# A change to a kernel

A Trainium2 kernel in Tile for eight cores. Each change is traced through the code before it is run; then its result is given, and at the end why.

## The inputs

From the reference program:

~~~python
kernel_name = 'mk_seq_postln_d2_jaxref_r8_8f603c'
~~~

The reference program's inputs, by name, type and shape, before any split over the cores:

~~~text
L0_attn_hidden_states: bfloat16 [16, 256, 128]
L0_attn_q_a: bfloat16 [16, 128, 64]
L0_attn_q_b: bfloat16 [16, 64, 8]
L0_attn_k_a: bfloat16 [16, 128, 64]
L0_attn_k_b: bfloat16 [16, 64, 8]
L0_attn_v_w: bfloat16 [128, 128]
L0_attn_v_b: bfloat16 [128]
L0_attn_o_w: bfloat16 [128, 128]
L0_attn_o_b: bfloat16 [128]
L0_ffn_w1_w: bfloat16 [512, 128]
L0_ffn_w1_s: bfloat16 [512]
L0_ffn_w2_w: bfloat16 [512, 128]
L0_ffn_w2_s: bfloat16 [512]
L0_ffn_h1_w: bfloat16 [512, 512]
L0_ffn_h1_s: bfloat16 [512]
L0_ffn_h2_w: bfloat16 [512, 512]
L0_ffn_h2_s: bfloat16 [512]
L0_ffn_w3_w: bfloat16 [128, 512]
L0_ffn_w3_s: bfloat16 [128]
L1_attn_W_qkv: bfloat16 [128, 384]
L1_attn_b_qkv: bfloat16 [384]
L1_attn_W_out: bfloat16 [128, 128]
L1_attn_b_out: bfloat16 [128]
L1_ffn_gate_W: bfloat16 [8, 128]
L1_ffn_gate_b: bfloat16 [8]
L1_ffn_wi_W: bfloat16 [512, 128]
L1_ffn_wi_b: bfloat16 [512]
L1_ffn_wo_W: bfloat16 [128, 512]
L1_ffn_wo_b: bfloat16 [128]
L1_ffn_lora_A: bfloat16 [8, 4, 128]
L1_ffn_lora_B: bfloat16 [8, 512, 4]
~~~

## The kernel

This version passes the check below.

~~~python
from contextlib import ExitStack
from concourse import bass, mybir
from concourse.masks import make_identity
F32 = mybir.dt.float32
BF = mybir.dt.bfloat16
I32 = mybir.dt.int32
ACT = mybir.ActivationFunctionType
ALU = mybir.AluOpType
AX = mybir.AxisListType
H = 16
P = 128
def input_shard_spec():
    return {"L0_attn_hidden_states": (("core_a", "core_b", "hbm"), None, None)}
def kernel(tc, ins, outs):
    nc = tc.nc
    out = outs[0]
    g = {k: v for k, v in ins.items()}
    nosync = mybir.DependencyInfo(mybir.DependencyClass.NoSync, mybir.DependencyReason.DATA)
    def after(a, b):
        if b is None:
            return
        tc.add_manual_dep(a.ins, b.ins.name, nosync, reason="issue order")
    with ExitStack() as es:
        const = es.enter_context(tc.sbuf_pool(name="const", bufs=1))
        ps = es.enter_context(tc.psum_pool(name="ps", bufs=3))
        wk = es.enter_context(tc.sbuf_pool(name="wk", bufs=2))
        mode = {"safe": False}
        def ms_tile(shape, dt, name):
            if mode["safe"]:
                return ps.tile(shape, dt, name=name, tag="sc", bufs=2)
            return ps.tile(shape, dt, name=name, tag="ms")
        def po_tile():
            if mode["safe"]:
                return ps.tile([P, 2, H, 9], F32, name="po", tag="sc", bufs=2)
            return ps.tile([P, 2, H, 9], F32, name="po", tag="po", bufs=1)
        def wt(shape, dt, name, tag=None, bufs=2):
            tag = tag or name
            if mode["safe"]:
                return wk.tile(shape, dt, name=name, tag="f_" + tag.replace("km1", "km0"), bufs=1)
            return wk.tile(shape, dt, name=name, tag=tag, bufs=bufs)
        def sc_tile(shape, dt, name):
            return ps.tile(shape, dt, name=name, tag="sc", bufs=2)
        x = g["L0_attn_hidden_states"]
        xf = x[:, :, :].rearrange("s t d -> (s t) d")
        xt = const.tile([P, 4, P], BF, name="xtok")
        nc.scalar.dma_start(out=xt[:], in_=xf.rearrange("(i p) d -> p i d", p=P))
        def a_load(nm):
            t = const.tile([P, 1, 1024], BF, name=nm + "aT")
            v = g[f"L0_attn_{nm}_a"][:, :, :].rearrange("h (c par) r -> (h c) (par r)", par=2)
            nc.sync.dma_start_transpose(out=t[:], in_=v)
            return t
        aT = {"k": a_load("k"), "q": a_load("q")}
        bn = const.tile([32, 512], BF, name="bn")
        nc.gpsimd.dma_start(out=bn[16:32, :], in_=g["L0_attn_k_b"][:, :, :].rearrange("h r e -> h (r e)"))
        nc.gpsimd.dma_start(out=bn[0:16, :], in_=g["L0_attn_q_b"][:, :, :].rearrange("h r e -> h (r e)"))
        vwn = const.tile([P, P], BF, name="vwn")
        nc.scalar.dma_start(out=vwn[:], in_=g["L0_attn_v_w"][:, :])
        def load_T(name, rows, cols):
            nb = cols // 128
            t = const.tile([P, nb, rows], BF, name=name + "_T")
            nc.sync.dma_start_transpose(out=t[:], in_=g[name][:, :])
            return t
        def bload(name, n):
            t = const.tile([P, n], BF, name=name + "_b")
            nc.gpsimd.dma_start(out=t[:], in_=g[name][:].partition_broadcast(P))
            return t
        def sload(shape, src, name):
            t = const.tile(shape, BF, name=name)
            nc.sync.dma_start(out=t[:], in_=src)
            return t
        w1T = load_T("L0_ffn_w1_w", 512, 128)
        w2T = load_T("L0_ffn_w2_w", 512, 128)
        h1T = load_T("L0_ffn_h1_w", 512, 512)
        owT = load_T("L0_attn_o_w", 128, 128)
        h2T = load_T("L0_ffn_h2_w", 512, 512)
        w3T = load_T("L0_ffn_w3_w", 128, 512)
        vb0 = sload([P, 1], g["L0_attn_v_b"][:].rearrange("(p o) -> p o", o=1), "vb0")
        ob0 = sload([1, P], g["L0_attn_o_b"][:].rearrange("(o n) -> o n", o=1), "ob0")
        wqkv = sload([P, 384], g["L1_attn_W_qkv"][:, :], "wqkv")
        bq1 = sload([P, 3], g["L1_attn_b_qkv"][:].rearrange("(c p) -> p c", p=P), "bq1")
        wout = sload([P, P], g["L1_attn_W_out"][:, :], "wout")
        bo1 = sload([1, P], g["L1_attn_b_out"][:].rearrange("(o n) -> o n", o=1), "bo1")
        bwo = sload([1, P], g["L1_ffn_wo_b"][:].rearrange("(o n) -> o n", o=1), "bwo")
        wiT = load_T("L1_ffn_wi_W", 512, 128)
        woT = load_T("L1_ffn_wo_W", 128, 512)
        gw = sload([8, P], g["L1_ffn_gate_W"][:, :], "gw")
        la = sload([32, P], g["L1_ffn_lora_A"][:, :, :].rearrange("e r d -> (e r) d"), "la")
        lbn = sload([8, 512, 4], g["L1_ffn_lora_B"][:, :, :], "lbn")
        wib = sload([8, 512], g["L1_ffn_wi_b"][:].partition_broadcast(8), "wib")
        ident = const.tile([P, P], BF, name="ident")
        make_identity(nc, ident[:])
        warm = const.tile([P, 1], F32, name="warm")
        nc.vector.memset(warm[:], 0.0)
        nc.scalar.activation(out=warm[:], in_=warm[:], func=ACT.Exp)
        w1s = bload("L0_ffn_w1_s", 512)
        w2s = bload("L0_ffn_w2_s", 512)
        h1s = bload("L0_ffn_h1_s", 512)
        h2s = bload("L0_ffn_h2_s", 512)
        w3s = bload("L0_ffn_w3_s", 128)
        gbias = bload("L1_ffn_gate_b", 8)
        mask = const.tile([P, H], F32, name="mask")
        nc.vector.tensor_reduce(out=mask[:], in_=ident[:].rearrange("p (h e) -> p h e", h=H), axis=AX.X, op=ALU.add)
        mhalf = const.tile([P, 2], F32, name="mhalf")
        nc.vector.memset(mhalf[:], -0.5)
        ones = const.tile([P, P], BF, name="ones")
        nc.vector.memset(ones[:], 1.0)
        vaug = {}
        for l in range(2):
            for s in range(2):
                t = const.tile([P, 2, H, 9], BF, name=f"vaug{l}{s}")
                nc.gpsimd.memset(t[:], 1.0)
                vaug[l, s] = t
        def dtransp(o, i):
            v = i.rearrange("p (c par) -> p par c", par=2)
            for par in range(2):
                nc.tensor.transpose(out=o[64 * par:64 * par + 64, :], in_=v[:, par, :], identity=ident[:])
        b2 = const.tile([P, 32, 2, 8], BF, name="b2")
        nc.vector.memset(b2[:], 0.0)
        pb = ms_tile([P, 8, 32], BF, "pb")
        for e in range(8):
            src = bn[:].rearrange("h (r e) -> h e r", e=8)[:, e, :]
            for par in range(2):
                nc.tensor.transpose(out=pb[64 * par:64 * par + 64, e, :], in_=src, identity=ident[0:32, 0:32])
        for par in range(2):
            r = slice(64 * par, 64 * par + 64)
            nc.vector.tensor_copy(out=b2[r, :, par, :], in_=pb[r].rearrange("r e c -> r c e"))
        wfold = {nm: const.tile([P, P], BF, name=nm + "fold") for nm in "kq"}
        def fold(nm, eng):
            pw = sc_tile([64, H, 2, 8], F32, "pw")
            off = 16 if nm == "k" else 0
            for h in range(H):
                nc.tensor.matmul(out=pw[:, h], lhsT=aT[nm][:, 0, h * 64:h * 64 + 64], rhs=b2[:, off + h],
                                 start=True, stop=True)
            for par in range(2):
                eng(out=wfold[nm][64 * par:64 * par + 64, :].rearrange("c (h e) -> c h e", h=H), in_=pw[:, :, par, :])
        fold("k", nc.vector.tensor_copy)
        xT = const.tile([P, 512], BF, name="xT0")
        for s in range(2):
            px = ms_tile([P, 2, P], BF, "px")
            for i in range(2):
                dtransp(px[:, i, :], xt[:, 2 * s + i, :])
            (nc.vector.tensor_copy if s == 0 else nc.scalar.copy)(
                out=xT[:, 256 * s:256 * s + 256], in_=px[:].rearrange("p i t -> p (i t)"))
            if s == 0:
                fold("q", nc.scalar.copy)
        vwT = const.tile([P, P], BF, name="vwT")
        def prep_v():
            pvw = ms_tile([P, P], BF, "pvw")
            dtransp(pvw[:], vwn[:])
            nc.scalar.copy(out=vwT[:], in_=pvw[:])
        bq1f = const.tile([P, 3], F32, name="bq1f")
        isE = float(1.0 / (128.0 ** 0.5))
        am = {}
        for s in range(2):
            am[s] = const.tile([P, 2, P], BF, name=f"am{s}")
        LB = const.tile([P, 512], BF, name="LB")
        GA = const.tile([P, 40], BF, name="GA")
        ewt = const.tile([P, 8], F32, name="ewt")
        crow = {}
        fin = {s: const.tile([P, 2, P], BF, name=f"fin{s}") for s in range(2)}
        every = {s: const.tile([P, 8, 2 * P], BF, name=f"every{s}") for s in range(2)}
        pin = {}
        def const_row(name, b, vcol=None, w=None, vscale=1.0, pe=None, dve=None):
            t = const.tile([P, P], BF, name=name)
            nc.gpsimd.memset(t[:], 0.0)
            if vcol is None:
                after(nc.vector.tensor_copy(out=t[0:1, :], in_=b[:]), dve)
            else:
                pr = ms_tile([1, P], F32, "pr")
                after(nc.tensor.matmul(out=pr[:], lhsT=vcol, rhs=w, start=True, stop=True), pe)
                after(nc.vector.scalar_tensor_tensor(out=t[0:1, :], in0=pr[:], scalar=vscale, in1=b[:],
                                                     op0=ALU.mult, op1=ALU.add), dve)
            crow[name] = t
        def scale_w(wT, nb, n, sc_, behind):
            i = nc.vector.tensor_tensor(out=wT[:], in0=wT[:], in1=sc_[:].unsqueeze(1).to_broadcast([P, nb, n]),
                                        op=ALU.mult)
            after(i, behind)
            return i
        def prep_l0():
            i = scale_w(w1T, 1, 512, w1s, pin["qkv01"])
            i = scale_w(w2T, 1, 512, w2s, i)
            scale_w(h1T, 4, 512, h1s, i)
        def prep_l0b():
            const_row("c0", ob0, vb0[:], owT[:, 0, :], pe=pin["pv"], dve=pin["y00"])
            i = scale_w(h2T, 4, 512, h2s, pin["y00"])
            scale_w(w3T, 4, 128, w3s, i)
        def prep_l1():
            pe, dve = pin["pe"], pin["dve"]
            after(nc.vector.tensor_copy(out=bq1f[:], in_=bq1[:]), dve)
            const_row("c1", bo1, bq1[:, 2:3], wout[:], isE, pe=pe, dve=dve)
            const_row("cwo", bwo, dve=dve)
            pg = ms_tile([P, 40], BF, "pg")
            after(nc.tensor.transpose(out=pg[:, 0:8], in_=gw[:], identity=ident[0:8, 0:8]), pe)
            after(nc.tensor.transpose(out=pg[:, 8:40], in_=la[:], identity=ident[0:32, 0:32]), pe)
            nc.vector.tensor_copy(out=GA[:, 0:8], in_=pg[:, 0:8])
            nc.vector.tensor_copy(out=GA[:, 8:40].rearrange("p (r e) -> p r e", r=4),
                                  in_=pg[:, 8:40].rearrange("p (e r) -> p r e", r=4))
            nc.gpsimd.memset(LB[:], 0.0)
            after(nc.gpsimd.tensor_copy(out=LB[32:40, :], in_=wib[:]), pin["pool"])
            pl = ms_tile([32, 512], F32, "plb")
            for r in range(4):
                sel = const.tile([8, 32], BF, name=f"sel{r}")
                nc.gpsimd.memset(sel[:], 0.0)
                nc.gpsimd.tensor_copy(out=sel[:, r * 8:(r + 1) * 8], in_=ident[0:8, 0:8])
                after(nc.tensor.matmul(out=pl[:], lhsT=sel[:], rhs=lbn[:, :, r], start=(r == 0), stop=(r == 3)), pe)
            nc.vector.tensor_copy(out=LB[0:32, :], in_=pl[:])
            for e in range(8):
                nc.gpsimd.memset(ewt[:, e:e + 1], float(8 - e))
            for s in range(2):
                nc.gpsimd.memset(am[s][:], 0.0)
        def even_odd(xTs):
            return xTs.rearrange("d (p b) -> d b p", b=2)
        def qkv(l, s, xTs, fast=False):
            q = wt([P, 256], BF, "qT", tag=f"qT{s}")
            km = wt([P, H, 256], BF, "km", tag=f"km{s}", bufs=1)
            wq = wfold["q"][:] if l == 0 else wqkv[:, 0:128]
            wkk = wfold["k"][:] if l == 0 else wqkv[:, 128:256]
            wv = vwT[:] if l == 0 else wqkv[:, 256:384]
            xq = xTs if l == 0 else even_odd(xTs)
            pk = ms_tile([P, 256], F32, "pk")
            pq = ms_tile([P, 256], F32, "pq")
            nc.tensor.matmul(out=pk[:], lhsT=wkk, rhs=xTs, start=True, stop=True)
            nc.tensor.matmul(out=pq[:] if l == 0 else pq[:].rearrange("p (b t) -> p b t", b=2), lhsT=wq, rhs=xq,
                             start=True, stop=True)
            k = wt([P, 256], BF, "kT", tag=f"kT{s}")
            if l == 0:
                nc.vector.tensor_copy(out=k[:], in_=pk[:])
                (nc.scalar.copy if fast else nc.vector.tensor_copy)(out=q[:], in_=pq[:])
            else:
                nc.vector.tensor_scalar_add(k[:], pk[:], bq1f[:, 1:2])
                nc.vector.tensor_scalar_add(q[:], pq[:], bq1f[:, 0:1])
            for h in range(H):
                nc.vector.tensor_scalar_mul(km[:, h, :], k[:], mask[:, h:h + 1])
                if fast and h == 3:
                    prep_v()
            pv = ms_tile([P, 2, P], F32, "pvv")
            for b in range(2):
                nc.tensor.matmul(out=pv[:, b, :], lhsT=xTs[:, b * P:(b + 1) * P], rhs=wv, start=True, stop=True)
            va = vaug[l, s]
            vo = va[:, :, :, 0:8]
            vi = pv[:].rearrange("p b (h e) -> p b h e", h=H)
            for b in range(2):
                if l == 0:
                    pin["qkv01"] = nc.vector.tensor_copy(out=vo[:, b], in_=vi[:, b])
                else:
                    nc.vector.tensor_scalar_mul(vo[:, b], vi[:, b], isE)
            return q, km, va
        SC = {0: float(1.0 / (8.0 ** 0.5)), 1: 1.0}
        def attn(l, s, qkm, res):
            q, km, va = qkm
            po = po_tile()
            w = 384 if l == 0 else 512
            for c in range(8):
                sc = sc_tile([P, 2, 512], F32, "sc")
                pr = wt([P, 2, 512], BF, "pr", tag="prob", bufs=6)
                for b in range(2):
                    h = 2 * c + b
                    nc.tensor.matmul(out=sc[:, b, 0:256], lhsT=km[:, h, 0:128], rhs=q[:], start=True, stop=True)
                    if l == 0:
                        nc.tensor.matmul(out=sc[:, b, 256:384], lhsT=km[:, h, 128:256], rhs=q[:, 128:256],
                                         start=True, stop=True)
                    else:
                        nc.tensor.matmul(out=sc[:, b, 256:512], lhsT=km[:, h, 128:256], rhs=q[:],
                                         start=True, stop=True)
                ex = nc.scalar.activation(out=pr[:, :, 0:w], in_=sc[:, :, 0:w], func=ACT.Exp, scale=SC[l])
                if "exp_after" in pin:
                    after(ex, pin.pop("exp_after"))
                pin["last_exp"] = ex
                if l == 0:
                    dg = pr[:].rearrange("p b (u t) -> p b u t", u=4)[:, :, 0:3:2, :]
                    nc.gpsimd.affine_select(out=dg, in_=dg, pattern=[[0, 2], [0, 2], [1, 128]],
                                            compare_op=ALU.is_ge, fill=0.0, base=0, channel_multiplier=-1)
                for b in range(2):
                    h = 2 * c + b
                    if l == 0:
                        nc.tensor.matmul(out=po[:, 0, h, :], lhsT=pr[:, b, 0:128], rhs=va[:, 0, h, :],
                                         start=True, stop=True)
                        nc.tensor.matmul(out=po[:, 1, h, :], lhsT=pr[:, b, 128:256], rhs=va[:, 0, h, :],
                                         start=True, stop=False)
                        pin["pv"] = nc.tensor.matmul(out=po[:, 1, h, :], lhsT=pr[:, b, 256:384], rhs=va[:, 1, h, :],
                                                     start=False, stop=True)
                    else:
                        for qb in range(2):
                            for kb in range(2):
                                o = kb * 256 + qb * 128
                                nc.tensor.matmul(out=po[:, qb, h, :], lhsT=pr[:, b, o:o + 128], rhs=va[:, kb, h, :],
                                                 start=(kb == 0), stop=(kb == 1))
                yield
            res.append(normalize(l, s, po, True))
        def normalize(l, s, po, checked):
            rec = wt([P, 2, H], F32, "rec", tag="rec")
            nc.vector.reciprocal(out=rec[:], in_=po[:, :, :, 8])
            y = wt([P, 2, P], BF, "y", tag="y")
            for qb in range(2):
                pin[f"y{l}{s}"] = nc.vector.tensor_tensor(
                    out=y[:, qb, :].rearrange("p (h e) -> p h e", h=H), in0=po[:, qb, :, 0:8],
                                        in1=rec[:, qb, :].unsqueeze(2).to_broadcast([P, H, 8]), op=ALU.mult)
            if checked:
                ok = okt[s]
                lo = wt([P, 2 * H], F32, "lo", tag="lo")
                r = rec[:].rearrange("p b h -> p (b h)")
                nc.vector.tensor_scalar(out=lo[:], in0=r, scalar1=1e25, scalar2=None, op0=ALU.is_le)
                nc.vector.scalar_tensor_tensor(out=ok[:, l, :], in0=r, scalar=1e-27, in1=lo[:],
                                               op0=ALU.is_ge, op1=ALU.mult)
            return y
        okt = {s: const.tile([P, 2, 2 * H], BF, name=f"okt{s}") for s in range(2)}
        def attn_safe(l, s, qkm):
            q, km, va = qkm
            po = po_tile()
            for h in range(H):
                for qb in range(2):
                    pss = ms_tile([P, 256], F32, "pss")
                    nc.tensor.matmul(out=pss[:], lhsT=q[:, qb * P:(qb + 1) * P], rhs=km[:, h, :],
                                     start=True, stop=True)
                    sb = wt([P, 256], F32, "sb", tag="sb")
                    nc.vector.tensor_copy(out=sb[:], in_=pss[:])
                    if l == 0:
                        nc.gpsimd.affine_select(out=sb[:], in_=sb[:], pattern=[[-1, 256]], compare_op=ALU.is_ge,
                                                fill=-3.0e38, base=qb * P, channel_multiplier=1)
                    mx = wt([P, 1], F32, "smx", tag="smx")
                    nc.vector.tensor_reduce(out=mx[:], in_=sb[:], axis=AX.X, op=ALU.max)
                    nc.vector.tensor_scalar_mul(mx[:], mx[:], -SC[l])
                    pr = wt([P, 256], BF, "spr", tag="spr")
                    nc.scalar.activation(out=pr[:], in_=sb[:], func=ACT.Exp, scale=SC[l], bias=mx[:])
                    pt = ms_tile([P, 2, P], BF, "spt")
                    for kb in range(2):
                        nc.tensor.transpose(out=pt[:, kb, :], in_=pr[:, kb * P:(kb + 1) * P], identity=ident[:])
                    pT = wt([P, 2, P], BF, "spT", tag="spT")
                    nc.vector.tensor_copy(out=pT[:], in_=pt[:])
                    for kb in range(2):
                        nc.tensor.matmul(out=po[:, qb, h, :], lhsT=pT[:, kb, :], rhs=va[:, kb, h, :],
                                         start=(kb == 0), stop=(kb == 1))
            return normalize(l, s, po, False)
        def transp(y, tag):
            pt = ms_tile([P, 2, P], BF, "ptr")
            for b in range(2):
                nc.tensor.transpose(out=pt[:, b, :], in_=y[:, b, :], identity=ident[:])
            o = wt([P, 256], BF, "oT", tag=tag)
            nc.vector.tensor_copy(out=o[:], in_=pt[:].rearrange("p b t -> p (b t)"))
            return o
        def resid(pp, res_tok=None, res_T=None, cr=None):
            if res_tok is not None:
                nc.tensor.matmul(out=pp[:], lhsT=ident[:], rhs=res_tok, start=True, stop=False)
            else:
                for b in range(2):
                    nc.tensor.matmul(out=pp[:, b, :], lhsT=res_T[:, b, :], rhs=ident[:], start=(b == 0), stop=False)
            if cr is not None:
                nc.tensor.matmul(out=pp[:], lhsT=ones[:], rhs=cr[:].unsqueeze(1).to_broadcast([P, 2, P]),
                                 start=False, stop=False)
        def ln(pp, xn):
            st = wt([P, 2, 6], F32, "st", tag="st")
            mv = wt([P, 2, 2], F32, "mv", tag="mv")
            for b in range(2):
                nc.vector.bn_stats(out=st[:, b, :], in_=pp[:, b, :])
                nc.vector.bn_aggr(out=mv[:, b, :], in_=st[:, b, :])
            ve = wt([P, 2], F32, "ve", tag="ve")
            nc.vector.tensor_scalar_add(ve[:], mv[:, :, 1], 1e-5)
            rs = wt([P, 2], F32, "rs", tag="rs")
            i = nc.gpsimd.tensor_tensor(out=rs[:], in0=ve[:], in1=mhalf[:], op=ALU.pow)
            pin["pool"] = i
            for b in range(2):
                pin["dve"] = nc.vector.tensor_scalar(out=xn[:, b, :], in0=pp[:, b, :], scalar1=mv[:, b, 0:1],
                                                     scalar2=rs[:, b:b + 1], op0=ALU.subtract, op1=ALU.mult)
            return i
        def proj_ln(y, w, cr, xn, res_tok=None, res_T=None):
            pp = ms_tile([P, 2, P], F32, "pp")
            resid(pp, res_tok, res_T, cr)
            yT = transp(y, "yT")
            for b in range(2):
                pin["pe"] = nc.tensor.matmul(out=pp[:, b, :], lhsT=yT[:, b * P:(b + 1) * P], rhs=w,
                                             start=False, stop=(b == 1))
            return ln(pp, xn)
        def ffn0(xTs, res, xn, s, fast):
            h = wt([P, 4, 256], BF, "h0", tag="h0")
            for hf in range(2):
                u1 = ms_tile([P, 2, 256], F32, "u1")
                u2 = ms_tile([P, 2, 256], F32, "u2")
                for m in range(2):
                    mt = hf * 2 + m
                    nc.tensor.matmul(out=u1[:, m, :], lhsT=w1T[:, 0, mt * P:(mt + 1) * P], rhs=xTs, start=True, stop=True)
                for m in range(2):
                    mt = hf * 2 + m
                    nc.tensor.matmul(out=u2[:, m, :], lhsT=w2T[:, 0, mt * P:(mt + 1) * P], rhs=xTs, start=True, stop=True)
                th = wt([P, 2, 256], F32, "th", tag="th")
                t = nc.scalar.activation(out=th[:], in_=u1[:], func=ACT.Tanh, scale=0.5)
                if fast and s == 0 and hf == 0:
                    pin["tanh0"] = t
                v = wt([P, 2, 256], F32, "v", tag="v")
                nc.vector.scalar_tensor_tensor(out=v[:], in0=th[:], scalar=1.0, in1=u2[:], op0=ALU.add, op1=ALU.mult)
                nc.vector.scalar_tensor_tensor(out=h[:, 2 * hf:2 * hf + 2, :], in0=v[:], scalar=0.5, in1=u1[:],
                                               op0=ALU.mult, op1=ALU.mult)
            for wT, tg in ((h1T, "h1"), (h2T, "h2")):
                hn = wt([P, 4, 256], BF, name=tg, tag=tg)
                for hf in range(2):
                    u = ms_tile([P, 2, 256], F32, "u")
                    for m in range(2):
                        mt = hf * 2 + m
                        for kt in range(4):
                            nc.tensor.matmul(out=u[:, m, :], lhsT=wT[:, kt, mt * P:(mt + 1) * P], rhs=h[:, kt, :],
                                             start=(kt == 0), stop=(kt == 3))
                    ge = nc.scalar.activation(out=hn[:, 2 * hf:2 * hf + 2, :], in_=u[:], func=ACT.Gelu)
                    if fast:
                        if "gelu_after" in pin:
                            after(ge, pin.pop("gelu_after"))
                        pin["last_gelu"] = ge
                h = hn
            pp = ms_tile([P, 2, P], F32, "pp")
            resid(pp, res)
            for b in range(2):
                for kt in range(4):
                    nc.tensor.matmul(out=pp[:, b, :], lhsT=h[:, kt, b * P:(b + 1) * P], rhs=w3T[:, kt, :],
                                     start=False, stop=(b == 1 and kt == 3))
            return ln(pp, xn)
        def ffn1(s, xTs, res, xn):
            pl = ms_tile([P, 2, 40], F32, "plg")
            for b in range(2):
                nc.tensor.matmul(out=pl[:, b, :], lhsT=xTs[:, b * P:(b + 1) * P], rhs=GA[:], start=True, stop=True)
            lg = wt([P, 2, 8], F32, "lg", tag="lg")
            nc.vector.tensor_tensor(out=lg[:], in0=pl[:, :, 0:8], in1=gbias[:].unsqueeze(1).to_broadcast([P, 2, 8]), op=ALU.add)
            mx = wt([P, 2], F32, "mx", tag="mx")
            nc.vector.tensor_reduce(out=mx[:], in_=lg[:], axis=AX.X, op=ALU.max)
            eq = wt([P, 2, 8], F32, "eq", tag="eq")
            nc.vector.tensor_tensor(out=eq[:], in0=lg[:], in1=mx[:].unsqueeze(2).to_broadcast([P, 2, 8]), op=ALU.is_ge)
            nc.vector.tensor_tensor(out=eq[:], in0=eq[:], in1=ewt[:].unsqueeze(1).to_broadcast([P, 2, 8]), op=ALU.mult)
            m2 = wt([P, 2], F32, "m2", tag="m2")
            nc.vector.tensor_reduce(out=m2[:], in_=eq[:], axis=AX.X, op=ALU.max)
            a = am[s]
            nc.vector.tensor_tensor(out=a[:, :, 32:40], in0=eq[:], in1=m2[:].unsqueeze(2).to_broadcast([P, 2, 8]), op=ALU.is_equal)
            for b in range(2):
                nc.vector.tensor_tensor(out=a[:, b, 0:32].rearrange("p (r e) -> p r e", r=4),
                                        in0=pl[:, b, 8:40].rearrange("p (r e) -> p r e", r=4),
                                        in1=a[:, b, 32:40].unsqueeze(1).to_broadcast([P, 4, 8]), op=ALU.mult)
            aT_ = transp(a, "aT")
            h = wt([P, 4, 256], BF, "hr", tag="hr")
            for hf in range(2):
                u = ms_tile([P, 2, 256], F32, "u")
                for m in range(2):
                    ms_ = slice((hf * 2 + m) * P, (hf * 2 + m + 1) * P)
                    nc.tensor.matmul(out=u[:, m, :], lhsT=wiT[:, 0, ms_], rhs=xTs, start=True, stop=False)
                    nc.tensor.matmul(out=u[:, m, :], lhsT=LB[:, ms_], rhs=aT_[:], start=False, stop=True)
                if hf == 0 or s == 0:
                    nc.vector.tensor_scalar_max(h[:, 2 * hf:2 * hf + 2, :], u[:], 0.0)
                else:
                    nc.scalar.activation(out=h[:, 2 * hf:2 * hf + 2, :], in_=u[:], func=ACT.Relu)
            pp = ms_tile([P, 2, P], F32, "pp")
            resid(pp, res, None, crow["cwo"])
            for b in range(2):
                for kt in range(4):
                    nc.tensor.matmul(out=pp[:, b, :], lhsT=h[:, kt, b * P:(b + 1) * P], rhs=woT[:, kt, :],
                                     start=False, stop=(b == 1 and kt == 3))
            return ln(pp, xn)
        def xs(s):
            return xT[:, s * 256:(s + 1) * 256]
        def run(gen, at=None):
            for n, _ in enumerate(gen):
                if at and n in at:
                    at[n]()
        def post0(s, y, fast=True):
            x1 = wt([P, 2, P], BF, "x1", tag=f"x1{s}")
            p = proj_ln(y, owT[:, 0, :], crow["c0"], x1, res_tok=xt[:, 2 * s:2 * s + 2, :])
            x1T = transp(x1, f"xTa{s}")
            x2 = wt([P, 2, P], BF, "x2", tag=f"x2{s}")
            ffn0(x1T[:], x1[:], x2, s, fast)
            return transp(x2, f"xTb{s}"), p
        def post1(s, y, x2T):
            x3 = wt([P, 2, P], BF, "x3", tag=f"x3{s}")
            proj_ln(y, wout[:], crow["c1"], x3, res_T=even_odd(x2T[:]))
            x3T = transp(x3, f"xTc{s}")
            return ffn1(s, x3T[:], x3[:], fin[s])
        def guard(s):
            pk = ms_tile([1, 2 * 2 * H], F32, "pok")
            nc.tensor.matmul(out=pk[:], lhsT=ones[:, 0:1], rhs=okt[s][:].rearrange("p l r -> p (l r)"),
                             start=True, stop=True)
            cf = wt([1, 1], F32, "cf", tag="cf")
            nc.vector.tensor_reduce(out=cf[:], in_=pk[:], axis=AX.X, op=ALU.add)
            ci = wt([1, 1], I32, "ci", tag="ci")
            nc.vector.tensor_copy(out=ci[:], in_=cf[:])
            good = nc.values_load(ci[0:1, 0:1], engines=[mybir.EngineType.PE, mybir.EngineType.Activation,
                                                         mybir.EngineType.DVE, mybir.EngineType.Pool],
                                  min_val=0, max_val=P * 4 * H)
            mode["safe"] = True
            with tc.If(good < P * 4 * H):
                q0 = qkv(0, s, xs(s))
                y = attn_safe(0, s, q0)
                x2T, _ = post0(s, y, False)
                q1 = qkv(1, s, x2T[:])
                y = attn_safe(1, s, q1)
                post1(s, y, x2T)
            mode["safe"] = False
        of = out[:, :, :].rearrange("(r s) (p b) d -> s p r (b d)", s=2, b=2)
        def send(s, first):
            with tc.collective(replica_groups=[list(range(8))], shared_outs=[every[s][:]], sems=1) as cc:
                after(cc_sig(cc), first)
                inc = cc.remote_dma_broadcast_einops(every[s][:], fin[s][:].rearrange("p b d -> p (b d)"),
                                                     remote_sem=cc.sems[0], repeat="R p f -> S p R f")
                cc.wait_inc(cc.sems[0], inc, acquire=[every[s][:]])
            for k in range(2):
                eng = nc.sync if k == 0 else nc.scalar
                eng.dma_start(out=of[s][:, 4 * k:4 * k + 4], in_=every[s][:, 4 * k:4 * k + 4, :])
        class cc_sig:
            def __init__(self, cc):
                self.ins = cc.barrier_signals[0]
        q00 = qkv(0, 0, xs(0), fast=True)
        ys = {}
        box = {}
        def q01():
            box["q"] = qkv(0, 1, xs(1))
        r = []
        run(attn(0, 0, q00, r), {1: q01, 4: prep_l0})
        prep_l0b()
        run(attn(0, 1, box["q"], r))
        pin["gelu_after"] = pin["last_exp"]
        x2T0, p0 = post0(0, r[0])
        after(pin["last_gelu"], pin["tanh0"])
        x2T1, p1 = post0(1, r[1])
        prep_l1()
        pin["exp_after"] = pin["last_gelu"]
        r = []
        q10 = qkv(1, 0, x2T0[:])
        run(attn(1, 0, q10, r))
        q11 = qkv(1, 1, x2T1[:])
        run(attn(1, 1, q11, r))
        z0 = post1(0, r[0], x2T0)
        guard(0)
        send(0, p1)
        z1 = post1(1, r[1], x2T1)
        guard(1)
        send(1, z0)
~~~

## The check

Each version is built for the chip and then run in the instruction-level simulator with its race detector on. The run must end, and the outputs must be finite and agree with the reference within bounds. A version can fail by a data race, a semaphore race, a deadlock, NaN or inf, wrong values, a read of memory that it has not written, or a refusal by the build. The simulator fills memory that was never written with NaN and refuses most reads of bytes that still belong to an earlier tile. Tile gives a tile its slot at its first write; tiles of one tag take their slots in the order in which the code first writes them, while other ready work may be reordered; a deadlock over slots is found when the kernel is built. The race detector takes semaphore waits and drains, with what follows from them, as order. Queue order serves between TensorE's matmuls and transposes, except in the row-tile case below; on another engine it does not order a compute instruction's write after an earlier compute instruction's read, whatever the distance. It also counts as data races, when nothing orders them, two engines on one PSUM bank and 32-partition quadrant, reads included; two matmuls from different row tiles of one tiling mode into one bank and quadrant; and two Pool instructions in which different Q7 cores both read or both write the same 16 partitions, the cores being counted from each operand's start partition. A wait on an engine's compute instruction covers its earlier compute instructions. Most reads of SBUF or PSUM bytes last written under another tensor's name are refused, padding included.

## Change 1, to the kernel above

~~~diff
--- before.py
+++ after.py
@@ -22,7 +22,7 @@
         tc.add_manual_dep(a.ins, b.ins.name, nosync, reason="issue order")
     with ExitStack() as es:
         const = es.enter_context(tc.sbuf_pool(name="const", bufs=1))
-        ps = es.enter_context(tc.psum_pool(name="ps", bufs=3))
+        ps = es.enter_context(tc.psum_pool(name="ps", bufs=4))
         wk = es.enter_context(tc.sbuf_pool(name="wk", bufs=2))
         mode = {"safe": False}
         def ms_tile(shape, dt, name):
@@ -32,7 +32,7 @@
         def po_tile():
             if mode["safe"]:
                 return ps.tile([P, 2, H, 9], F32, name="po", tag="sc", bufs=2)
-            return ps.tile([P, 2, H, 9], F32, name="po", tag="po", bufs=1)
+            return ps.tile([P, 2, H, 9], F32, name="po", tag="ms")
         def wt(shape, dt, name, tag=None, bufs=2):
             tag = tag or name
             if mode["safe"]:
@@ -43,6 +43,9 @@
         x = g["L0_attn_hidden_states"]
         xf = x[:, :, :].rearrange("s t d -> (s t) d")
         xt = const.tile([P, 4, P], BF, name="xtok")
+        bn = {nm: const.tile([H, 512], BF, name=f"bn{nm}") for nm in "kq"}
+        for nm in "kq":
+            nc.scalar.dma_start(out=bn[nm][:], in_=g[f"L0_attn_{nm}_b"][:, :, :].rearrange("h r e -> h (r e)"))
         nc.scalar.dma_start(out=xt[:], in_=xf.rearrange("(i p) d -> p i d", p=P))
         def a_load(nm):
             t = const.tile([P, 1, 1024], BF, name=nm + "aT")
@@ -50,11 +53,8 @@
             nc.sync.dma_start_transpose(out=t[:], in_=v)
             return t
         aT = {"k": a_load("k"), "q": a_load("q")}
-        bn = const.tile([32, 512], BF, name="bn")
-        nc.gpsimd.dma_start(out=bn[16:32, :], in_=g["L0_attn_k_b"][:, :, :].rearrange("h r e -> h (r e)"))
-        nc.gpsimd.dma_start(out=bn[0:16, :], in_=g["L0_attn_q_b"][:, :, :].rearrange("h r e -> h (r e)"))
         vwn = const.tile([P, P], BF, name="vwn")
-        nc.scalar.dma_start(out=vwn[:], in_=g["L0_attn_v_w"][:, :])
+        nc.sync.dma_start(out=vwn[:], in_=g["L0_attn_v_w"][:, :])
         def load_T(name, rows, cols):
             nb = cols // 128
             t = const.tile([P, nb, rows], BF, name=name + "_T")
@@ -97,7 +97,8 @@
         h1s = bload("L0_ffn_h1_s", 512)
         h2s = bload("L0_ffn_h2_s", 512)
         w3s = bload("L0_ffn_w3_s", 128)
-        gbias = bload("L1_ffn_gate_b", 8)
+        gbr = const.tile([1, 8], BF, name="gbr")
+        nc.gpsimd.dma_start(out=gbr[:], in_=g["L1_ffn_gate_b"][:].rearrange("(o n) -> o n", o=1))
         mask = const.tile([P, H], F32, name="mask")
         nc.vector.tensor_reduce(out=mask[:], in_=ident[:].rearrange("p (h e) -> p h e", h=H), axis=AX.X, op=ALU.add)
         mhalf = const.tile([P, 2], F32, name="mhalf")
@@ -114,36 +115,38 @@
             v = i.rearrange("p (c par) -> p par c", par=2)
             for par in range(2):
                 nc.tensor.transpose(out=o[64 * par:64 * par + 64, :], in_=v[:, par, :], identity=ident[:])
-        b2 = const.tile([P, 32, 2, 8], BF, name="b2")
-        nc.vector.memset(b2[:], 0.0)
-        pb = ms_tile([P, 8, 32], BF, "pb")
-        for e in range(8):
-            src = bn[:].rearrange("h (r e) -> h e r", e=8)[:, e, :]
+        wfold = {nm: const.tile([P, P], BF, name=nm + "fold") for nm in "kq"}
+        b2 = {nm: const.tile([P, H, 2, 8], BF, name="b2" + nm) for nm in "kq"}
+        def prep_b(nm):
+            nc.vector.memset(b2[nm][:], 0.0)
+            pb = ms_tile([P, 8, H], BF, "pb")
+            for e in range(8):
+                src = bn[nm][:].rearrange("h (r e) -> h e r", e=8)[:, e, :]
+                for par in range(2):
+                    nc.tensor.transpose(out=pb[64 * par:64 * par + 64, e, :], in_=src, identity=ident[0:H, 0:H])
             for par in range(2):
-                nc.tensor.transpose(out=pb[64 * par:64 * par + 64, e, :], in_=src, identity=ident[0:32, 0:32])
-        for par in range(2):
-            r = slice(64 * par, 64 * par + 64)
-            nc.vector.tensor_copy(out=b2[r, :, par, :], in_=pb[r].rearrange("r e c -> r c e"))
-        wfold = {nm: const.tile([P, P], BF, name=nm + "fold") for nm in "kq"}
-        def fold(nm, eng):
+                r = slice(64 * par, 64 * par + 64)
+                (nc.vector.tensor_copy if par == 0 else nc.scalar.copy)(
+                    out=b2[nm][r, :, par, :], in_=pb[r].rearrange("r e c -> r c e"))
+        def fold(nm):
             pw = sc_tile([64, H, 2, 8], F32, "pw")
-            off = 16 if nm == "k" else 0
             for h in range(H):
-                nc.tensor.matmul(out=pw[:, h], lhsT=aT[nm][:, 0, h * 64:h * 64 + 64], rhs=b2[:, off + h],
+                nc.tensor.matmul(out=pw[:, h], lhsT=aT[nm][:, 0, h * 64:h * 64 + 64], rhs=b2[nm][:, h],
                                  start=True, stop=True)
             for par in range(2):
-                eng(out=wfold[nm][64 * par:64 * par + 64, :].rearrange("c (h e) -> c h e", h=H), in_=pw[:, :, par, :])
-        fold("k", nc.vector.tensor_copy)
+                (nc.vector.tensor_copy if par == 0 else nc.scalar.copy)(
+                    out=wfold[nm][64 * par:64 * par + 64, :].rearrange("c (h e) -> c h e", h=H), in_=pw[:, :, par, :])
         xT = const.tile([P, 512], BF, name="xT0")
-        for s in range(2):
+        def prep_x(s):
             px = ms_tile([P, 2, P], BF, "px")
             for i in range(2):
                 dtransp(px[:, i, :], xt[:, 2 * s + i, :])
             (nc.vector.tensor_copy if s == 0 else nc.scalar.copy)(
                 out=xT[:, 256 * s:256 * s + 256], in_=px[:].rearrange("p i t -> p (i t)"))
-            if s == 0:
-                fold("q", nc.scalar.copy)
         vwT = const.tile([P, P], BF, name="vwT")
+        prep_b("k")
+        fold("k")
+        prep_x(0)
         def prep_v():
             pvw = ms_tile([P, P], BF, "pvw")
             dtransp(pvw[:], vwn[:])
@@ -155,6 +158,7 @@
             am[s] = const.tile([P, 2, P], BF, name=f"am{s}")
         LB = const.tile([P, 512], BF, name="LB")
         GA = const.tile([P, 40], BF, name="GA")
+        GB = const.tile([P, 40], BF, name="GB")
         ewt = const.tile([P, 8], F32, name="ewt")
         crow = {}
         fin = {s: const.tile([P, 2, P], BF, name=f"fin{s}") for s in range(2)}
@@ -185,7 +189,7 @@
             i = scale_w(h2T, 4, 512, h2s, pin["y00"])
             scale_w(w3T, 4, 128, w3s, i)
         def prep_l1():
-            pe, dve = pin["pe"], pin["dve"]
+            pe, dve = pin["pv"], pin["y01"]
             after(nc.vector.tensor_copy(out=bq1f[:], in_=bq1[:]), dve)
             const_row("c1", bo1, bq1[:, 2:3], wout[:], isE, pe=pe, dve=dve)
             const_row("cwo", bwo, dve=dve)
@@ -195,6 +199,8 @@
             nc.vector.tensor_copy(out=GA[:, 0:8], in_=pg[:, 0:8])
             nc.vector.tensor_copy(out=GA[:, 8:40].rearrange("p (r e) -> p r e", r=4),
                                   in_=pg[:, 8:40].rearrange("p (e r) -> p r e", r=4))
+            nc.gpsimd.memset(GB[:], 0.0)
+            after(nc.vector.tensor_copy(out=GB[0:1, 0:8], in_=gbr[:]), dve)
             nc.gpsimd.memset(LB[:], 0.0)
             after(nc.gpsimd.tensor_copy(out=LB[32:40, :], in_=wib[:]), pin["pool"])
             pl = ms_tile([32, 512], F32, "plb")
@@ -217,22 +223,33 @@
             wkk = wfold["k"][:] if l == 0 else wqkv[:, 128:256]
             wv = vwT[:] if l == 0 else wqkv[:, 256:384]
             xq = xTs if l == 0 else even_odd(xTs)
+            k = wt([P, 256], BF, "kT", tag=f"kT{s}")
             pk = ms_tile([P, 256], F32, "pk")
+            nc.tensor.matmul(out=pk[:], lhsT=wkk, rhs=xTs, start=True, stop=True)
+            if l == 0:
+                nc.vector.tensor_copy(out=k[:], in_=pk[:])
+            else:
+                nc.vector.tensor_scalar_add(k[:], pk[:], bq1f[:, 1:2])
+            if fast:
+                prep_b("q")
+                fold("q")
             pq = ms_tile([P, 256], F32, "pq")
-            nc.tensor.matmul(out=pk[:], lhsT=wkk, rhs=xTs, start=True, stop=True)
             nc.tensor.matmul(out=pq[:] if l == 0 else pq[:].rearrange("p (b t) -> p b t", b=2), lhsT=wq, rhs=xq,
                              start=True, stop=True)
-            k = wt([P, 256], BF, "kT", tag=f"kT{s}")
             if l == 0:
-                nc.vector.tensor_copy(out=k[:], in_=pk[:])
                 (nc.scalar.copy if fast else nc.vector.tensor_copy)(out=q[:], in_=pq[:])
             else:
-                nc.vector.tensor_scalar_add(k[:], pk[:], bq1f[:, 1:2])
                 nc.vector.tensor_scalar_add(q[:], pq[:], bq1f[:, 0:1])
-            for h in range(H):
-                nc.vector.tensor_scalar_mul(km[:, h, :], k[:], mask[:, h:h + 1])
-                if fast and h == 3:
-                    prep_v()
+            def kmask(h, eng=nc.vector):
+                eng.tensor_scalar_mul(km[:, h, :], k[:], mask[:, h:h + 1])
+            for h in range(4):
+                kmask(h)
+            if l == 1 and not mode["safe"]:
+                for h in range(8, H):
+                    kmask(h, nc.gpsimd)
+            if fast:
+                prep_v()
+                prep_x(1)
             pv = ms_tile([P, 2, P], F32, "pvv")
             for b in range(2):
                 nc.tensor.matmul(out=pv[:, b, :], lhsT=xTs[:, b * P:(b + 1) * P], rhs=wv, start=True, stop=True)
@@ -244,6 +261,8 @@
                     pin["qkv01"] = nc.vector.tensor_copy(out=vo[:, b], in_=vi[:, b])
                 else:
                     nc.vector.tensor_scalar_mul(vo[:, b], vi[:, b], isE)
+            for h in range(4, 8 if l == 1 and not mode["safe"] else H):
+                kmask(h)
             return q, km, va
         SC = {0: float(1.0 / (8.0 ** 0.5)), 1: 1.0}
         def attn(l, s, qkm, res):
@@ -370,11 +389,19 @@
                 pin["pe"] = nc.tensor.matmul(out=pp[:, b, :], lhsT=yT[:, b * P:(b + 1) * P], rhs=w,
                                              start=False, stop=(b == 1))
             return ln(pp, xn)
+        def u_tile(small):
+            if small:
+                return ms_tile([P, 2, 256], F32, "u")[:]
+            return sc_tile([P, 2, 256], F32, "u")[:]
         def ffn0(xTs, res, xn, s, fast):
             h = wt([P, 4, 256], BF, "h0", tag="h0")
             for hf in range(2):
-                u1 = ms_tile([P, 2, 256], F32, "u1")
-                u2 = ms_tile([P, 2, 256], F32, "u2")
+                if fast and s == 0:
+                    u1 = ms_tile([P, 2, 256], F32, "u1")
+                    u2 = ms_tile([P, 2, 256], F32, "u2")
+                else:
+                    u12 = sc_tile([P, 2, 2, 256], F32, "u12")
+                    u1, u2 = u12[:, 0], u12[:, 1]
                 for m in range(2):
                     mt = hf * 2 + m
                     nc.tensor.matmul(out=u1[:, m, :], lhsT=w1T[:, 0, mt * P:(mt + 1) * P], rhs=xTs, start=True, stop=True)
@@ -389,59 +416,66 @@
                 nc.vector.scalar_tensor_tensor(out=v[:], in0=th[:], scalar=1.0, in1=u2[:], op0=ALU.add, op1=ALU.mult)
                 nc.vector.scalar_tensor_tensor(out=h[:, 2 * hf:2 * hf + 2, :], in0=v[:], scalar=0.5, in1=u1[:],
                                                op0=ALU.mult, op1=ALU.mult)
+            yield
             for wT, tg in ((h1T, "h1"), (h2T, "h2")):
+                u = sc_tile([P, 4, 256], F32, "u")
                 hn = wt([P, 4, 256], BF, name=tg, tag=tg)
                 for hf in range(2):
-                    u = ms_tile([P, 2, 256], F32, "u")
                     for m in range(2):
                         mt = hf * 2 + m
                         for kt in range(4):
-                            nc.tensor.matmul(out=u[:, m, :], lhsT=wT[:, kt, mt * P:(mt + 1) * P], rhs=h[:, kt, :],
+                            nc.tensor.matmul(out=u[:, mt, :], lhsT=wT[:, kt, mt * P:(mt + 1) * P], rhs=h[:, kt, :],
                                              start=(kt == 0), stop=(kt == 3))
-                    ge = nc.scalar.activation(out=hn[:, 2 * hf:2 * hf + 2, :], in_=u[:], func=ACT.Gelu)
+                    ge = nc.scalar.activation(out=hn[:, 2 * hf:2 * hf + 2, :], in_=u[:, 2 * hf:2 * hf + 2, :],
+                                              func=ACT.Gelu)
                     if fast:
                         if "gelu_after" in pin:
                             after(ge, pin.pop("gelu_after"))
                         pin["last_gelu"] = ge
                 h = hn
+                yield
             pp = ms_tile([P, 2, P], F32, "pp")
             resid(pp, res)
             for b in range(2):
                 for kt in range(4):
                     nc.tensor.matmul(out=pp[:, b, :], lhsT=h[:, kt, b * P:(b + 1) * P], rhs=w3T[:, kt, :],
                                      start=False, stop=(b == 1 and kt == 3))
-            return ln(pp, xn)
+            ln(pp, xn)
         def ffn1(s, xTs, res, xn):
             pl = ms_tile([P, 2, 40], F32, "plg")
-            for b in range(2):
-                nc.tensor.matmul(out=pl[:, b, :], lhsT=xTs[:, b * P:(b + 1) * P], rhs=GA[:], start=True, stop=True)
-            lg = wt([P, 2, 8], F32, "lg", tag="lg")
-            nc.vector.tensor_tensor(out=lg[:], in0=pl[:, :, 0:8], in1=gbias[:].unsqueeze(1).to_broadcast([P, 2, 8]), op=ALU.add)
+            nc.tensor.matmul(out=pl[:], lhsT=ones[:], rhs=GB[:].unsqueeze(1).to_broadcast([P, 2, 40]),
+                             start=True, stop=False)
+            for b in range(2):
+                nc.tensor.matmul(out=pl[:, b, :], lhsT=xTs[:, b * P:(b + 1) * P], rhs=GA[:], start=False, stop=(b == 1))
             mx = wt([P, 2], F32, "mx", tag="mx")
-            nc.vector.tensor_reduce(out=mx[:], in_=lg[:], axis=AX.X, op=ALU.max)
+            nc.vector.tensor_reduce(out=mx[:], in_=pl[:, :, 0:8], axis=AX.X, op=ALU.max)
             eq = wt([P, 2, 8], F32, "eq", tag="eq")
-            nc.vector.tensor_tensor(out=eq[:], in0=lg[:], in1=mx[:].unsqueeze(2).to_broadcast([P, 2, 8]), op=ALU.is_ge)
-            nc.vector.tensor_tensor(out=eq[:], in0=eq[:], in1=ewt[:].unsqueeze(1).to_broadcast([P, 2, 8]), op=ALU.mult)
+            for b in range(2):
+                nc.vector.scalar_tensor_tensor(out=eq[:, b, :], in0=pl[:, b, 0:8], scalar=mx[:, b:b + 1], in1=ewt[:],
+                                               op0=ALU.is_ge, op1=ALU.mult)
             m2 = wt([P, 2], F32, "m2", tag="m2")
             nc.vector.tensor_reduce(out=m2[:], in_=eq[:], axis=AX.X, op=ALU.max)
             a = am[s]
-            nc.vector.tensor_tensor(out=a[:, :, 32:40], in0=eq[:], in1=m2[:].unsqueeze(2).to_broadcast([P, 2, 8]), op=ALU.is_equal)
-            for b in range(2):
-                nc.vector.tensor_tensor(out=a[:, b, 0:32].rearrange("p (r e) -> p r e", r=4),
-                                        in0=pl[:, b, 8:40].rearrange("p (r e) -> p r e", r=4),
-                                        in1=a[:, b, 32:40].unsqueeze(1).to_broadcast([P, 4, 8]), op=ALU.mult)
+            for b in range(2):
+                nc.vector.scalar_tensor_tensor(out=a[:, b, 0:32].rearrange("p (r e) -> p r e", r=4),
+                                               in0=eq[:, b, :].unsqueeze(1).to_broadcast([P, 4, 8]),
+                                               scalar=m2[:, b:b + 1],
+                                               in1=pl[:, b, 8:40].rearrange("p (r e) -> p r e", r=4),
+                                               op0=ALU.is_equal, op1=ALU.mult)
+            nc.vector.tensor_tensor(out=a[:, :, 32:40], in0=eq[:], in1=m2[:].unsqueeze(2).to_broadcast([P, 2, 8]),
+                                    op=ALU.is_equal)
             aT_ = transp(a, "aT")
             h = wt([P, 4, 256], BF, "hr", tag="hr")
             for hf in range(2):
-                u = ms_tile([P, 2, 256], F32, "u")
+                u = u_tile(s == 0)
                 for m in range(2):
                     ms_ = slice((hf * 2 + m) * P, (hf * 2 + m + 1) * P)
                     nc.tensor.matmul(out=u[:, m, :], lhsT=wiT[:, 0, ms_], rhs=xTs, start=True, stop=False)
                     nc.tensor.matmul(out=u[:, m, :], lhsT=LB[:, ms_], rhs=aT_[:], start=False, stop=True)
                 if hf == 0 or s == 0:
-                    nc.vector.tensor_scalar_max(h[:, 2 * hf:2 * hf + 2, :], u[:], 0.0)
+                    nc.vector.tensor_scalar_max(h[:, 2 * hf:2 * hf + 2, :], u, 0.0)
                 else:
-                    nc.scalar.activation(out=h[:, 2 * hf:2 * hf + 2, :], in_=u[:], func=ACT.Relu)
+                    nc.scalar.activation(out=h[:, 2 * hf:2 * hf + 2, :], in_=u, func=ACT.Relu)
             pp = ms_tile([P, 2, P], F32, "pp")
             resid(pp, res, None, crow["cwo"])
             for b in range(2):
@@ -451,17 +485,18 @@
             return ln(pp, xn)
         def xs(s):
             return xT[:, s * 256:(s + 1) * 256]
-        def run(gen, at=None):
-            for n, _ in enumerate(gen):
-                if at and n in at:
-                    at[n]()
-        def post0(s, y, fast=True):
+        def step(gen, n=1):
+            for _ in range(n):
+                next(gen, None)
+        def post0(s, y, res, fast=True):
             x1 = wt([P, 2, P], BF, "x1", tag=f"x1{s}")
-            p = proj_ln(y, owT[:, 0, :], crow["c0"], x1, res_tok=xt[:, 2 * s:2 * s + 2, :])
+            pin[f"x1{s}"] = proj_ln(y, owT[:, 0, :], crow["c0"], x1, res_tok=xt[:, 2 * s:2 * s + 2, :])
             x1T = transp(x1, f"xTa{s}")
+            yield
             x2 = wt([P, 2, P], BF, "x2", tag=f"x2{s}")
-            ffn0(x1T[:], x1[:], x2, s, fast)
-            return transp(x2, f"xTb{s}"), p
+            yield from ffn0(x1T[:], x1[:], x2, s, fast)
+            res.append(transp(x2, f"xTb{s}"))
+            yield
         def post1(s, y, x2T):
             x3 = wt([P, 2, P], BF, "x3", tag=f"x3{s}")
             proj_ln(y, wout[:], crow["c1"], x3, res_T=even_odd(x2T[:]))
@@ -482,7 +517,9 @@
             with tc.If(good < P * 4 * H):
                 q0 = qkv(0, s, xs(s))
                 y = attn_safe(0, s, q0)
-                x2T, _ = post0(s, y, False)
+                r = []
+                step(post0(s, y, r, False), 99)
+                x2T = r[0]
                 q1 = qkv(1, s, x2T[:])
                 y = attn_safe(1, s, q1)
                 post1(s, y, x2T)
@@ -500,29 +537,44 @@
         class cc_sig:
             def __init__(self, cc):
                 self.ins = cc.barrier_signals[0]
-        q00 = qkv(0, 0, xs(0), fast=True)
-        ys = {}
-        box = {}
-        def q01():
-            box["q"] = qkv(0, 1, xs(1))
-        r = []
-        run(attn(0, 0, q00, r), {1: q01, 4: prep_l0})
+        r, x2, z = [], {0: [], 1: []}, []
+        a00 = attn(0, 0, qkv(0, 0, xs(0), fast=True), r)
+        step(a00, 2)
+        q01 = qkv(0, 1, xs(1))
+        step(a00, 2)
+        prep_l0()
+        step(a00, 9)
+        a01 = attn(0, 1, q01, r)
+        step(a01, 3)
         prep_l0b()
-        run(attn(0, 1, box["q"], r))
+        p0 = post0(0, r[0], x2[0])
+        step(p0)
+        step(a01, 9)
         pin["gelu_after"] = pin["last_exp"]
-        x2T0, p0 = post0(0, r[0])
-        after(pin["last_gelu"], pin["tanh0"])
-        x2T1, p1 = post0(1, r[1])
+        step(p0)
+        p1 = post0(1, r[1], x2[1])
+        step(p1)
+        step(p0)
+        step(p1)
+        step(p0)
+        step(p1)
+        step(p0)
+        pin["exp_after"] = None
+        q10 = qkv(1, 0, x2[0][0][:])
+        step(p1)
+        pin["exp_after"] = pin["last_gelu"]
         prep_l1()
-        pin["exp_after"] = pin["last_gelu"]
-        r = []
-        q10 = qkv(1, 0, x2T0[:])
-        run(attn(1, 0, q10, r))
-        q11 = qkv(1, 1, x2T1[:])
-        run(attn(1, 1, q11, r))
-        z0 = post1(0, r[0], x2T0)
+        a10 = attn(1, 0, q10, z)
+        step(a10, 2)
+        step(p1)
+        q11 = qkv(1, 1, x2[1][0][:])
+        step(a10, 9)
+        a11 = attn(1, 1, q11, z)
+        step(a11, 3)
+        z0 = post1(0, z[0], x2[0][0])
+        step(a11, 9)
+        z1 = post1(1, z[1], x2[1][0])
         guard(0)
-        send(0, p1)
-        z1 = post1(1, r[1], x2T1)
+        send(0, z0)
         guard(1)
         send(1, z0)
~~~

### Trace

1. Hunks, in diff order.
   - `ps` goes from `bufs=3` to `bufs=4`, and `po` moves from its own tag to "ms".
   - `bn` is split into two 16-row tiles on the scalar queue, `vwn` moves to sync, and `gbias` becomes the one-row `gbr`.
   - `b2`, `prep_b`, `fold` and `prep_x` are split by q/k and by s, with the q part, `prep_v` and `prep_x(1)` called inside `qkv(..., fast=True)`.
   - `GB` [128,40] is new, filled in `prep_l1`, whose anchors become `pin["pv"]` and `pin["y01"]`.
   - `qkv` is reordered, with `kmask` partly on Pool for l == 1.
   - `ffn0` becomes a generator with `u12` and a four-row `u` in tag "sc". `ffn1` folds the gate bias into PSUM and uses `scalar_tensor_tensor`. `u_tile` is new.
   - `run` becomes `step`, `post0` becomes a generator, and the main sequence is interleaved anew. `send(0, ...)` is now anchored on `z0`.

2. PSUM space. Tag "sc" holds tiles of up to [128,2,512] fp32, which is 4096 bytes or 2 banks, in 2 slots: 4 banks. `u12` is 2·2·256·4 = 4096 bytes and `u` is 4·256·4 = 4096 bytes, so the tag does not grow. Tag "ms" has 4 slots of at most 2048 bytes: 4 banks. The old `po` tag has no remaining user, since safe mode also takes "sc". The total is 8 banks of 8, so it fits. Each matmul still writes inside one bank: `u[:, mt, :]` covers bytes 1024·mt to 1024·mt+1023.

3. Do the "ms" slots run out? `po` of a00 is held from its first P·V matmul until `normalize`. In between, `qkv(0, 1, ...)` takes pk, pq and pvv, each drained by its own copies: one held slot plus three passing ones. While a01 holds `po`, `c0`'s `pr` and p0's `pp` and `ptr` pass, which is again one plus at most three live together. In safe mode `po` takes one "sc" slot, and `pss` and `spt` alternate in the other, each with its reader emitted before the next write. No slot cycle appears.

4. Operand checks. `kmask(h, nc.gpsimd)` reads `k`, `mask` and writes `km`, all SBUF, so Pool touches no PSUM. In `ffn1`, `in0=eq` is SBUF and `in1=pl` is PSUM, and in the first form `in0=pl` is PSUM and `in1=ewt` is SBUF: one PSUM tensor each, within the limit that the Trainium skill's "PSUM — Partial Sum Buffer" page gives for a VectorE instruction. In `ffn0`, `v` takes `th` from SBUF and `u2` from PSUM, and the next op takes `v` and `u1`. These close.

5. The `plg` accumulation. The first matmul, `rhs=GB[:].unsqueeze(1).to_broadcast([P, 2, 40])`, has `start=True` over all 80 columns, and the two later ones have `start=False`. The bits set by the first make them add. `GB` is zero except row 0, columns 0 to 7, so the `ones` product yields the gate bias in every row. The arithmetic agrees with the old `lg`.

6. Names used inside `qkv(fast=True)`. `prep_b("k")`, `fold("k")` and `prep_x(0)` run before it. `wfold["q"]` is written by `fold("q")` before the `pq` matmul. `vwT` is written by `prep_v()` before `pv`, and xT columns 256 to 511 by `prep_x(1)` before `qkv(0, 1, ...)`. Every one of these reads follows its write.

7. Generator counts. `attn` yields 8 times, and the ninth `next` appends the result. a00 receives 2+2+9 steps, so `r[0]` and `pin["y00"]` exist at `prep_l0b()`, and `crow["c0"]` precedes p0's first step. `post0` yields at: x1, h0, h1, h2, then the transpose. p0 is stepped once early and four times after a01 ends, so its fifth step runs the final `ln` and `res.append(transp(...))`. Therefore `x2[0][0]` exists at the `q10` line. p1 has had three steps there.

8. The moved level-1 call. The new sequence is `pin["exp_after"] = None`, `q10 = qkv(1, 0, x2[0][0][:])`, `step(p1)`, `pin["exp_after"] = pin["last_gelu"]`, `prep_l1()`. In the earlier version `prep_l1()` stood before `q10`. Which bytes does `qkv` with l = 1 read that `prep_l1` writes?
   - It reads `wqkv` (loaded by DMA), `mask`, `vaug[1, 0]` (memset early), and `bq1f`.
   - The reads of the last are `nc.vector.tensor_scalar_add(k[:], pk[:], bq1f[:, 1:2])` and `nc.vector.tensor_scalar_add(q[:], pq[:], bq1f[:, 0:1])`.
   - `bq1f` is created by `const.tile([P, 3], F32, name="bq1f")`, which writes nothing. Its only write is `after(nc.vector.tensor_copy(out=bq1f[:], in_=bq1[:]), dve)` inside `prep_l1`.

9. Could scheduling rescue this read? Dependencies follow the order in which the code issues accesses. The two adds are issued first, so the later copy is a write after a read and is held behind them, never a producer for them. The anchor `after(..., dve)` also only delays the copy. No conditional path runs earlier that writes `bq1f`: both `guard` calls come at the end and contain no write to it. So on every schedule `bq1f[:, 1:2]` is read with no preceding write, and the tile does not even hold a slot by a first write yet.

10. Remaining places. `q11` is built after `prep_l1()`, so its read of `bq1f` is sound; `GA`, `GB`, `LB`, `ewt`, `am` and `crow["c1"]` are first read in `post1`, also later. `x2[1][0]` is appended by p1's fifth step, just before `q11`. `pin["exp_after"] = None` is overwritten before any `attn` step pops it.

11. Weighing. Slots, banks, operands and generator counts hold. The read of `bq1f` in `qkv(1, 0, ...)` before its only write is certain on every schedule. The forecast is that the first failure is a read of unwritten memory. If the read were let through, NaN in `k` and `q` would follow, and a refusal at build over the unplaced tile is a lesser possibility.

Verdict before the run: it reads memory that it has not written, or goes out of bounds (chance of passing: 3 in 100).

### Result

The version read memory that it had not written, or went out of bounds.

~~~text
concourse.bass_interp.WorkerFailure: Worker process crashed during simulation: 1 (exit code 1), 2 (exit code 1), 3 (exit code 1), 4 (exit code 1), 5 (exit code 1), 6 (exit code 1), 7 (exit code 1), 8 (exit code 1)
Worker 1 raised RuntimeError: Attempt to read data for sbuf tensor bq1f_238 (id: 52) accessed memory that's uninitialized
(The other workers' errors are in this exception's `raised`, and on stderr.)
~~~

## Trying a fix

Steps 8 and 9 hold: `bq1f_238` is the tile that `q10 = qkv(1, 0, x2[0][0][:])` reads before `prep_l1()` writes it. All eight workers failed; worker 1 names the tile. Moving only its copy ahead of `q10` supplies the write and leaves the interleaving intact.

~~~diff
--- before.py
+++ after.py
@@ -191,5 +191,4 @@
         def prep_l1():
             pe, dve = pin["pv"], pin["y01"]
-            after(nc.vector.tensor_copy(out=bq1f[:], in_=bq1[:]), dve)
             const_row("c1", bo1, bq1[:, 2:3], wout[:], isE, pe=pe, dve=dve)
             const_row("cwo", bwo, dve=dve)
@@ -560,4 +559,5 @@
         step(p1)
         step(p0)
+        after(nc.vector.tensor_copy(out=bq1f[:], in_=bq1[:]), pin["y01"])
         pin["exp_after"] = None
         q10 = qkv(1, 0, x2[0][0][:])
~~~

The copy now comes before both adds of `q10`, so Tile makes them wait for it, and `pin["y01"]` exists once `a01` has ended. No tile, slot or byte is added. The other products of `prep_l1` are first read in `post1`. What remains is a fault hidden by the early stop: a race in the Pool half of `kmask`, in the split PSUM reads or in the later sends. None is visible in the code, so a pass is likely. Chance of passing: 85 in 100.

The patched version passed the check.

The pass confirms that the bias copy, issued before `q10`, cures the fault; the patched version was not run on a chip. No order beyond the need is added: the copy keeps its anchor `pin["y01"]`, and the rest of `prep_l1` stays where the change put it. Nothing of the change is given up. Calling all of `prep_l1()` before `q10` would be another place to mend, at the price of moving its other work as well.

## Why change 1 failed

Tile takes dependencies from the order in which the code issues accesses, so a write issued after a read cannot feed it. That follows from the code's issue order and the result.

Before the change, `prep_l1()` stood ahead of `q10`, and the same two adds found their bias written.

The refusal is the simulator's: without it the code would add whatever bytes lay there to layer-1 `k` and `q` on s = 0. Wrong results could follow unless `guard` happened to trigger a recompute (not run).

The trace in hindsight. The forecast was right, by the right cause. Step 8 decided it and step 9 closed the way out.

One slip stands in step 8: "It reads" lists `vaug[1, 0]`. `qkv` only writes its columns 0:8 through `vo`; the reads are in `attn` and `attn_safe`, as `va[:, kb, h, :]`.

Recounted and sound: 4 + 4 banks; 80 columns in `plg`; a00's 2+2+9 steps against nine needed; five p0 steps and three p1 steps before `q10`.

The result settles step 11's lesser doubt: the build accepted the kernel and the simulator refused the read. The patched version, which keeps the tags and generators, supports steps 2 to 7. No step needed left-out lines.

To carry over. When a change reorders the calls of helper functions, list every tile that a moved-up call reads and find the writes that fill the bytes it reads; those writes must still be issued earlier in the code.
